# A change to a kernel

A Trainium2 kernel in raw Bass for eight cores. Each change is traced through the code before it is run; then its result is given, and at the end why.

## The inputs

The reference program's inputs, by name, type and shape, before any split over the cores:

~~~text
x: float32 [32, 128, 128]
ctx_1024: float32 [32, 77, 128]
g_xattn: float32 [2]
g_ffn: float32 [2]
L0_xattn_Wq: float32 [128, 128]
L0_xattn_Wkv: float32 [128, 256]
L0_xattn_Wo: float32 [128, 128]
L0_xattn_bo: float32 [128]
L0_ffn_W_enc: float32 [128, 256]
L0_ffn_b_enc: float32 [256]
L0_ffn_W_s2c: float32 [256, 64]
L0_ffn_b_s2c: float32 [64]
L0_ffn_Wr: float32 [64, 8]
L0_ffn_br: float32 [8]
L0_ffn_W1: float32 [8, 64, 128]
L0_ffn_b1: float32 [8, 128]
L0_ffn_W2: float32 [8, 128, 64]
L0_ffn_b2: float32 [8, 64]
L0_ffn_W_c2s: float32 [64, 256]
L0_ffn_b_c2s: float32 [256]
L0_ffn_W_dec: float32 [256, 128]
L0_ffn_b_dec: float32 [128]
L0_ffn_ln_g: float32 [128]
L0_ffn_ln_b: float32 [128]
L1_xattn_Wq: float32 [128, 128]
L1_xattn_bq: float32 [128]
L1_xattn_Wk: float32 [128, 128]
L1_xattn_bk: float32 [128]
L1_xattn_Wv: float32 [128, 128]
L1_xattn_bv: float32 [128]
L1_ffn_Wg: float32 [8, 128]
L1_ffn_routing_bias: float32 [8]
L1_ffn_W1: float32 [8, 341, 128]
L1_ffn_W2: float32 [8, 341, 128]
L1_ffn_W3: float32 [8, 128, 341]
L1_ffn_Ws1: float32 [341, 128]
L1_ffn_Ws2: float32 [341, 128]
L1_ffn_Ws3: float32 [128, 341]
~~~

## The kernel

This version passes the check below. Parts that the changes do not touch are left out, as marked.

~~~python
from contextlib import ExitStack
import numpy as np
import concourse.bass as bass
from concourse import mybir
CORES = 8
BATCHES, T, S, D = 32, 128, 77, 128
B = BATCHES // CORES
NB = 2
G = B // NB
GT = NB * T
AT, AS = B * T, B * S
HEADS = 16
HD = D // HEADS
NQ = 4
QUADS = HEADS // NQ
QR = NQ * HD
UNITS = B * QUADS
VP = 3 * (HD + 1)
E0, K0, M0, EH0, H0 = 8, 2, 64, 128, 256
# ... lines 20 to 56 left out
        self.sem, self.per = sem, per
    def upto(self, g, k=None):
        return g * self.per + (self.per if k is None else k)
class Norm:
# ... lines 61 to 65 left out
        self.steps = signal(f"{name}_steps", 2 * n + 2)
        self.rows, self.turned, self.full, self.high, self.low = (
            signal(f"{name}_{stage}", n if stage == "rows" else 1) if stage in stages else None
            for stage in ("rows", "turned", "full", "high", "low"))
# ... lines 70 to 73 left out
    def vector_stat(self, nc, g, t):
        nc.vector.bn_stats(self.stats[:, g * self.n + t, :], self.tile(g, t)).then_inc(self.steps.sem, 1)
    def vector_moment(self, nc, dve, g, t):
        dve.wait_ge(self.steps.sem, self.steps.upto(g, t + 1))
        nc.vector.bn_aggr(self.mv[:, g * self.n + t, :], self.stats[:, g * self.n + t, :]).then_inc(self.steps.sem, 1)
    def vector_moments(self, nc, dve, g):
        for t in range(self.n):
            self.vector_stat(nc, g, t)
        for t in range(self.n):
            self.vector_moment(nc, dve, g, t)
    def pool_inverse(self, nc, pool, g, exponent):
        v, y = (self.work[:, k, g * self.n:(g + 1) * self.n] for k in (0, 2))
        pool.wait_ge(self.steps.sem, self.steps.upto(g, 2 * self.n))
        nc.gpsimd.tensor_scalar(v, self.mv[:, g * self.n:(g + 1) * self.n, 1], 1.0, EPS, ALU.mult, ALU.add)\
            .then_inc(self.steps.sem, 1)
        pool.wait_ge(self.steps.sem, self.steps.upto(g, 2 * self.n + 1))
        nc.gpsimd.tensor_tensor(y, v, exponent[:, 0:self.n], ALU.pow).then_inc(self.steps.sem, 1)
# ... lines 91 to 127 left out
class Router:
    def __init__(self, signal, sb, name, k, tri, ident, extra, by_tanh):
        self.by_tanh = by_tanh
        self.plan = (0, "halve", 1, "invert", 2, "less", "square", "fourth", 3, 4, 5, 6, 7) if by_tanh else range(8)
# ... lines 132 to 142 left out
        self.logits = signal(f"{name}_logits", 1)
        self.steps = signal(f"{name}_steps", 9)
# ... lines 145 to 147 left out
        self.ranks = signal(f"{name}_ranks", 2)
# ... lines 149 to 169 left out
    def scalar_exp(self, nc, act, g):
        act.wait_ge(self.steps.sem, self.steps.upto(g, 2))
        if self.by_tanh:
            nc.scalar.activation(self.ex[:, :, :], self.d[:, :, :], ACT.Tanh, scale=TANH_SCALE).then_inc(self.exp.sem, 1)
        else:
            nc.scalar.activation(self.ex[:, :, :], self.d[:, :, :], ACT.Exp).then_inc(self.exp.sem, 1)
    def vector_gates(self, nc, dve, g):
        for i in self.plan:
            self.vector_step(nc, dve, g, i)
    def vector_step(self, nc, dve, g, i):
# ... lines 180 to 207 left out
        elif i == 6:
# ... lines 209 to 213 left out
            nc.vector.tensor_tensor(self.parts[:, :, 0:E0].bitcast(F32R), self.em[:, :, :], self.wide(self.tot), ALU.mult)\
                .then_inc(self.steps.sem, 1)
        else:
            n = self.n
            dve.wait_ge(self.steps.sem, self.steps.upto(g, 8))
            nc.vector.tensor_tensor(self.parts[:, :, n:n + E0].bitcast(F32R), self.d[:, :, :], self.parts[:, :, 0:E0],
                                    ALU.subtract).then_inc(self.steps.sem, 1)
    def tensor_turn(self, nc, pe, g, bank):
        pe.wait_ge(self.steps.sem, self.steps.upto(g))
# ... lines 223 to 225 left out
    def scalar_keep(self, nc, act, g, bank, out):
        act.wait_ge(self.turned.sem, self.turned.upto(g))
        nc.scalar.copy(out, bank[:, 0:GT]).then_inc(self.ready.sem, 1)
# ... lines 229 to 236 left out
def build(nc, x_d, ctxt_d, gates_d, wa_d, rows_d, const_d, ws_d, wf_d, wl_d, sel0_d, sel1_d, w1_d, w2_d, w3_d, out_d):
    with ExitStack() as ctx:
        def sb(name, shape, dt=F32):
            return ctx.enter_context(nc.sbuf_tensor(name, shape, dt))
# ... lines 241 to 257 left out
        exponent = sb("exponent", [128, B])
        sel0 = sb("sel0", [128, E0 * 128], F32R)
        banks = [ctx.enter_context(nc.psum_tensor(f"bank_{n}", [128, 512], F32)) for n in range(8)]
# ... lines 261 to 284 left out
        sel0_zeroed, parts_zeroed, sel1_zeroed, rows_zeroed = (
# ... lines 286 to 289 left out
        f_xn = sb("f_xn", [T, G, NB, D])
        f_xt = sb("f_xt", [D, G, GT])
# ... lines 292 to 296 left out
        c32 = sb("c32", [128, GT])
        cs = sb("cs", [128, G, GT], F32R)
        gt0 = sb("gt0", [128, G, GT], F32R)
# ... lines 300 to 306 stand in the diff
        bias_made, bias_ready = signal("bias_made"), signal("bias_ready", 2)
        enc_made, enc_tanh = signal("enc_made"), signal("enc_tanh", 2)
        c_made, c_full, c_high, c_ready, l_made = (signal(n) for n in ("c_made", "c_full", "c_high", "c_ready", "l_made"))
        z_made, g_made, r_ready, hp_ready, y_made = (
            signal(n, E0) for n in ("z_made", "g_made", "r_ready", "hp_ready", "y_made"))
        ys_high, ys_ready, m_made, d_made = (signal(n) for n in ("ys_high", "ys_ready", "m_made", "d_made"))
        m_tanh, dn_ready, f_bias, f_done = signal("m_tanh", 2), signal("dn_ready", NB), signal("f_bias"), signal("f_done", NB)
        bqs, bvt = sb("bqs", [128, 1]), sb("bvt", [128, D])
        kt, v1 = sb("kt", [D, AS]), sb("v1", [S, AT])
# ... lines 316 to 318 left out
        a_norm = Norm(signal, sb, "a_norm", G, NB, lambda g, t: x[:, g * NB + t, :], "rows", "turned", "full")
        b_norm = Norm(signal, sb, "b_norm", G, NB, lambda g, t: x[:, g * NB + t, :], "rows", "turned", "full", "high",
                      "low")
        router1 = Router(signal, sb, "router1", K1, cc("tri"), ident, 1, True)
        small_ready = signal("small_ready", 4)
        k1_made, k1_ready, v1_made, v1_ready = (signal(n) for n in ("k1_made", "k1_ready", "v1_made", "v1_ready"))
# ... lines 325 to 334 left out
        a0_norm = Norm(signal, sb, "a0_norm", 1, B, lambda g, t: x[:, t, :], "rows")
# ... lines 336 to 340 left out
        qz_zeroed, qz_ready = signal("qz_zeroed"), signal("qz_ready")
        s_full, s_max, ss_ready, t_full, p1_ready, pv_done = (
            signal(n) for n in ("s_full", "s_max", "ss_ready", "t_full", "p1_ready", "pv_done"))
# ... lines 344 to 349 stand in the diff
            wa = sb0("wa", [D, NA_COLS])
            xn = sb0("xn", [T, B, D])
            xt = sb0("xt", [D, AT])
# ... lines 353 to 355 left out
            kb = sb0("kb", [D, NQ, B, S])
            vr1 = sb0("vr1", [S, AT])
            vx = sb0("vx", [S, B, HEADS, VP], BF16)
# ... lines 359 to 365 left out
        with ExitStack() as l1:
            def sb1(name, shape, dt=F32):
                return l1.enter_context(nc.sbuf_tensor("l1_" + name, shape, dt))
            w3 = sb1("w3", [128, W1C])
            sel1 = sb1("sel1", [128, W1C], F32R)
            od = sb1("od", [D, GT])
            a_xn, b_xn = sb1("a_xn", [T, NB, D]), sb1("b_xn", [T, NB, D])
            a_xt = sb1("a_xt", [D, GT])
# ... lines 374 to 383 stand in the diff
        bank_s, bank_t, bank_o, bank_w, bank_m = banks[0:2], banks[2:4], banks[4:6], banks[6], banks[7]
        bank_z, bank_g, bank_y, bank_c = banks[0:2], banks[2:4], banks[4], banks[5]
        bank_f = [banks[7], banks[6]]
        bank_p, bank_r = banks[7], banks[6]
        bank_q = [banks[4:6], [banks[7], banks[6]]]
        bank_h1, bank_h2, bank_gate, bank_d = banks[0:2], banks[2:4], banks[4], banks[5:7]
# ... lines 390 to 410 left out
        def after_attention0(engine):
            engine.wait_ge(w_done.sem, B)
            engine.wait_ge(x_done.sem, B)
            engine.wait_ge(p2_ready.sem, UNITS)
            engine.wait_ge(ot_ready.sem, B)
# ... lines 416 to 418 left out
        with nc.Block() as block:
            @block.sync
            def _(sp_):
# ... lines 422 to 452 left out
                sp_.wait_ge(stored.sem, 16 * G)
            @block.gpsimd
            def _(pool):
                def second_part(u):
                    pool.wait_ge(p1_ready.sem, u + 1)
                    if u >= 4:
                        pool.wait_ge(pv_done.sem, u - 3)
                    nc.gpsimd.tensor_tensor(p2[:, u % 4, :], p32[:, u % 2, :], p1[:, u % 4, :], ALU.subtract)\
                        .then_inc(p2_ready.sem, 1)
                def piece_low_(i):
                    pool.wait_ge(piece_high.sem, i + 1)
                    nc.gpsimd.tensor_tensor(piece(low_of, i), came(i), piece(high_of, i).bitcast(F32), ALU.subtract)\
                        .then_inc(piece_low.sem, 1)
                def ffn_bias(g):
                    pool.wait_ge(gl_ready.sem, 1)
                    pool.wait_ge(f_norm.rows.sem, f_norm.rows.upto(g))
                    nc.gpsimd.tensor_tensor(xh_of(g), xh_of(g), gl[:, 1:2, :].to_broadcast([T, NB, D]), ALU.add)\
                        .then_inc(f_bias.sem, 1)
                def attention_bias(g):
                    pool.wait_ge(small_ready.sem, 4)
                    pool.wait_ge(a_norm.rows.sem, a_norm.rows.upto(g))
                    nc.gpsimd.tensor_tensor(xh_of(g), xh_of(g),
                                            bvt.rearrange("p (o d) -> p o d", o=1).to_broadcast([T, NB, D]), ALU.add)\
                        .then_inc(a_bias.sem, 1)
                nc.gpsimd.memset(exponent[:, :], -0.5).then_inc(exponent_set.sem, 1)
# ... lines 478 to 487 left out
                pool.wait_ge(a0_norm.rows.sem, B)
                nc.gpsimd.memset(sel0[:, :].bitcast(F32), 0.0).then_inc(sel0_zeroed.sem, 1)
                nc.gpsimd.memset(router0.parts[:, :, :], 0.0).then_inc(parts_zeroed.sem, 1)
                nc.gpsimd.memset(router1.parts[:, :, :], 0.0).then_inc(parts_zeroed.sem, 1)
# ... lines 492 to 496 left out
                pool.wait_ge(v_third.sem, 1)
                for u in range(UNITS):
# ... lines 499 to 532 stand in the diff
                def exps(u):
                    act.wait_ge(t_full.sem, u + 1)
                    if u >= 2:
                        act.wait_ge(p2_ready.sem, u - 1)
                    nc.scalar.activation(p32[:, u % 2, :], bank_t[u % 2][0:S, :], ACT.Exp)
                    if u >= 4:
                        act.wait_ge(pv_done.sem, u - 3)
                    nc.scalar.activation(p1[:, u % 4, :], bank_t[u % 2][0:S, :], ACT.Exp).then_inc(p1_ready.sem, 1)
                def turned(b):
                    act.wait_ge(on_turned.sem, b + 1)
                    nc.scalar.copy(ot[:, b % 2, :], bank_w[:, 0:T]).then_inc(ot_ready.sem, 1)
                def piece_high_(i):
                    act.wait_ge(piece_in[i % RING].sem, 16 * (i // RING + 1))
                    nc.scalar.copy(piece(high_of, i), came(i)).then_inc(piece_high.sem, 1)
                def front_turned(g):
                    f_norm.scalar_full(nc, act, g, bank_f[g], f_xt[:, g, :])
                def front_tanh(g):
# ... lines 550 to 552 left out
                    if g:
                        act.wait_ge(c_made.sem, g)
# ... lines 555 to 557 left out
                def front_input(g):
                    act.wait_ge(c_made.sem, g + 1)
                    if g == 0:
                        act.wait_ge(bias_ready.sem, 2)
                    if g:
                        act.wait_ge(l_made.sem, g)
# ... lines 564 to 569 stand in the diff
                    router0.scalar_keep(nc, act, g, bank_f[g], gt0[:, g, :])
                def relu(n):
                    act.wait_ge(z_made.sem, n + 1)
                    if n >= 2:
                        act.wait_ge(hp_ready.sem, n - 1)
                    nc.scalar.activation(r[:, n % 2, :], bank_z[n % 2][:, 0:GT], ACT.Relu, bias=wcol("b1", n % E0, 1))\
                        .then_inc(r_ready.sem, 1)
                def tail_high(g):
                    act.wait_ge(y_made.sem, y_made.upto(g))
                    if g:
                        act.wait_ge(m_made.sem, g)
                    nc.scalar.copy(ys[:, :], bank_y[:, 0:GT]).then_inc(ys_high.sem, 1)
                def tail_tanh(g):
                    act.wait_ge(m_made.sem, g + 1)
                    if g:
                        act.wait_ge(d_made.sem, g)
                    for i in range(2):
                        nc.scalar.activation(tm[:, i, :], bank_c[:, i * GT:(i + 1) * GT], ACT.Tanh,
                                             bias=half_b[:, 2 + i:3 + i], scale=0.5).then_inc(m_tanh.sem, 1)
# ... lines 589 to 592 left out
                def a_queries(g):
# ... lines 594 to 610 left out
                def a_turned(g):
# ... lines 612 to 614 left out
                    nc.scalar.copy(pt[:, :], bank_r[0:S, 0:GT]).then_inc(pt_ready.sem, 1)
# ... lines 616 to 622 left out
                def silu(n):
# ... lines 624 to 626 left out
                    nc.scalar.activation(si[:, n % 2, :], bank_h1[n % 2][:, 0:GT], ACT.Silu).then_inc(si_ready.sem, 1)
                def output(g):
# ... lines 629 to 631 left out
                    nc.scalar.copy(od[:, :], bank_d[g][:, 0:GT]).then_inc(od_ready.sem, 1)
# ... lines 633 to 645 left out
                nc.scalar.copy(vx_parts[:, :, :, 0, 0:HD], bank_w[0:S, :].rearrange(heads, b=B, h=HEADS))\
                    .then_inc(v_part.sem, 1)
                act.wait_ge(v_rest.sem, 1)
                nc.scalar.copy(vx_parts[:, :, :, 1, 0:HD], vr1.rearrange(heads, b=B, h=HEADS)).then_inc(v_part.sem, 1)
                for u in range(UNITS):
                    exps(u)
                    if u == 2:
                        act.wait_ge(small_in.sem, 32)
                        nc.scalar.activation(tg[:, :], g_raw[:, :], ACT.Tanh).then_inc(gate_tanh.sem, 1)
# ... lines 655 to 730 stand in the diff
                    if n == CH:
                        b_keep(1)
# ... lines 733 to 736 left out
            def _(dve):
# ... lines 738 to 756 left out
                def output_sum(b):
                    dve.wait_ge(pv_done.sem, QUADS * (b + 1))
# ... lines 759 to 777 left out
                def front_rows(g):
                    f_norm.vector_rows(nc, dve, g, f_xn[:, g, :, :])
                def front_input_low(g):
                    dve.wait_ge(c_full.sem, g + 1)
                    dve.wait_ge(c_high.sem, g + 1)
                    low = cs[M0:128, g, :]
                    nc.vector.tensor_tensor(low, c32[M0:128, :], low.bitcast(F32), ALU.subtract).then_inc(c_ready.sem, 1)
                def front_logits(g):
                    dve.wait_ge(l_made.sem, g + 1)
                    router0.vector_logits(nc, dve, g, bank_f[g], wcol("br"))
                    router0.vector_shift(nc, dve, g)
                def gated0(n):
                    dve.wait_ge(r_ready.sem, n + 1)
                    dve.wait_ge(g_made.sem, n + 1)
                    if n >= 3:
                        dve.wait_ge(y_made.sem, n - 2)
                    nc.vector.tensor_tensor(hp[:, n % 3, :], bank_g[n % 2][:, 0:GT], r[:, n % 2, :], ALU.mult)\
                        .then_inc(hp_ready.sem, 1)
                def tail_low(g):
                    dve.wait_ge(ys_high.sem, g + 1)
                    nc.vector.tensor_tensor(ys[M0:128, :], bank_y[M0:128, 0:GT], ys[M0:128, :].bitcast(F32), ALU.subtract)\
                        .then_inc(ys_ready.sem, 1)
                def tail_centre(g, t):
                    dve.wait_ge(gl_ready.sem, 1)
                    if g:
                        dve.wait_ge(f_done.sem, f_done.upto(g - 1))
                    dve.wait_ge(d_norm.steps.sem, d_norm.steps.upto(g, NB + t + 1))
                    nc.vector.scalar_tensor_tensor(out=dn[:, t, :], in0=bank_dec[g][:, t * D:(t + 1) * D],
                                                   scalar=d_norm.mean(g, t), in1=gl[:, 0, :], op0=ALU.subtract,
                                                   op1=ALU.mult).then_inc(dn_ready.sem, 1)
                def tail_add(g):
                    dve.wait_ge(d_norm.steps.sem, d_norm.steps.upto(g))
                    dve.wait_ge(dn_ready.sem, dn_ready.upto(g))
                    dve.wait_ge(f_bias.sem, g + 1)
                    for t in range(NB):
                        nc.vector.scalar_tensor_tensor(out=x[:, g * NB + t, :], in0=dn[:, t, :],
                                                       scalar=d_norm.inverse(g, t), in1=x[:, g * NB + t, :],
                                                       op0=ALU.mult, op1=ALU.add).then_inc(f_done.sem, 1)
                def a_norm_(g):
                    dve.wait_ge(f_done.sem, f_done.upto(g))
                    a_norm.vector_moments(nc, dve, g)
                def a_rows(g):
                    if g:
                        dve.wait_ge(a_norm.turned.sem, g)
                    a_norm.vector_rows(nc, dve, g, a_xn[:, :, :])
# ... lines 823 to 875 left out
                def b_logits(g):
                    dve.wait_ge(l1_made.sem, g + 1)
                    router1.vector_logits(nc, dve, g, bank_p, lcol("rb"))
                    router1.vector_shift(nc, dve, g)
# ... lines 880 to 903 left out
                def rows0(t):
                    nc.vector.tensor_scalar(xn[:, t, :], x[:, t, :], a0_norm.mean(0, t), a0_norm.inverse(0, t),
                                            ALU.subtract, ALU.mult).then_inc(a0_norm.rows.sem, 1)
# ... lines 907 to 913 left out
                def quad_queries(c, g):
                    rows = slice(c * QR, (c + 1) * QR)
# ... lines 916 to 925 left out
                dve.wait_ge(a0_norm.steps.sem, a0_norm.steps.upto(0))
# ... lines 927 to 943 left out
                for u in range(UNITS):
# ... lines 945 to 965 left out
                    if u == 2 * QUADS + 1:
                        dve.wait_ge(wl_in.sem, 16)
                        dve.wait_ge(parts_zeroed.sem, 2)
                        nc.vector.memset(router1.parts[:, :, E1:E1 + 1], 1.0).then_inc(small_ready.sem, 1)
                        nc.vector.memset(router1.parts[:, :, 2 * E1 + 1:2 * E1 + 2], 0.0).then_inc(small_ready.sem, 1)
                        nc.vector.tensor_scalar(bqs[:, :], lcol("bq"), D ** -0.5, None, ALU.mult)\
                            .then_inc(small_ready.sem, 1)
# ... lines 973 to 1024 stand in the diff
                        router1.vector_step(nc, dve, 1, k)
                    product(n)
                    if n == G * CH - 2:
                        gated1(n - 1)
# ... lines 1029 to 1059 stand in the diff
                    if n == 19:
                        b_low(1)
                    if n == 20:
                        b_logits(1)
                    for k in router_steps[1:]:
                        router1.vector_step(nc, dve, 1, k)
# ... lines 1066 to 1069 left out
            def _(pe):
                def keep_warm(bank, n):
                    for _ in range(n):
                        nc.tensor.matmul(bank[:, :], idle[:, 0:128], idle[:, :], start=True, stop=True)
# ... lines 1074 to 1085 left out
                def turn(u):
                    pe.wait_ge(ss_ready.sem, u + 1)
                    if u == 0:
                        pe.wait_ge(xt_ready.sem, G)
# ... lines 1090 to 1094 left out
                def weigh(u):
# ... lines 1096 to 1108 left out
                    last.then_inc(pv_done.sem, 1)
# ... lines 1110 to 1122 left out
                def front_turn(g):
                    f_norm.tensor_turn(nc, pe, g, bank_f[g], f_xn[:, g, :, :], ident)
                def front_encode(g):
                    pe.wait_ge(f_norm.full.sem, g + 1)
# ... lines 1127 to 1135 left out
                def front_input(g):
                    pe.wait_ge(enc_tanh.sem, enc_tanh.upto(g))
                    for i in range(2):
                        last = nc.tensor.matmul(bank_f[g][:, 0:GT], half_weights("s2c", i), te[:, i, :], start=i == 0,
                                                stop=i == 1)
                    last.then_inc(c_made.sem, 1)
# ... lines 1142 to 1150 left out
                def keys():
                    pe.wait_ge(wl_in.sem, 16)
                    pe.wait_ge(ss_ready.sem, UNITS)
                    nc.tensor.matmul(bank_s[0][:, 0:AS], lcol("k"), ctxt[:, :], start=True, stop=True)\
                        .then_inc(k1_made.sem, 1)
                def values():
                    for b in range(B):
                        last = nc.tensor.matmul(bank_s[1][0:S, b * D:(b + 1) * D], ctxt[:, b * S:(b + 1) * S], lcol("v"),
                                                start=True, stop=True)
                    last.then_inc(v1_made.sem, 1)
                def front_logits(g):
                    pe.wait_ge(c_full.sem, g + 1)
                    pe.wait_ge(c_high.sem, g + 1)
                    for t in range(NB):
                        last = nc.tensor.matmul(bank_f[g][:, t * E0:(t + 1) * E0], c32[:, t * T:(t + 1) * T],
                                                wcol("wr"), start=True, stop=True)
                    last.then_inc(l_made.sem, 1)
                def front_gates(g):
                    router0.tensor_turn(nc, pe, g, bank_f[g])
                def hidden(n):
# ... lines 1171 to 1176 left out
                    if n == 1:
                        pe.wait_ge(v1_ready.sem, 1)
# ... lines 1179 to 1184 left out
                def spread_gate0(n):
# ... lines 1186 to 1188 left out
                    if e == 0:
                        pe.wait_ge(router0.ready.sem, g + 1)
                    if n >= 2:
                        pe.wait_ge(hp_ready.sem, n - 1)
                    nc.tensor.matmul(bank_g[n % 2][:, 0:GT], sel0[:, e * 128:(e + 1) * 128], gt0[:, g, :], start=True,
                                     stop=True).then_inc(g_made.sem, 1)
                def expert_out(n):
                    g, e = divmod(n, E0)
                    if e == 0:
                        if g == 0:
                            pe.wait_ge(piece_low.sem, small)
# ... lines 1200 to 1205 left out
                    pe.wait_ge(hp_ready.sem, n + 1)
                    nc.tensor.matmul(bank_y[:, 0:GT], we2[:, e * 2 * M0:(e + 1) * 2 * M0], hp[:, n % 3, :], start=False,
# ... lines 1208 to 1213 left out
                        last = nc.tensor.matmul(bank_c[:, i * GT:(i + 1) * GT], high, ys[:, :], start=False, stop=True)
                    last.then_inc(m_made.sem, 1)
                def tail_decode_rows(g):
# ... lines 1217 to 1223 stand in the diff
                def tail_decode(g):
                    for i in range(2):
                        pe.wait_ge(m_tanh.sem, m_tanh.upto(g, i + 1))
                        for t in range(NB):
                            last = nc.tensor.matmul(bank_dec[g][:, t * D:(t + 1) * D], tm[:, i, t * T:(t + 1) * T],
                                                    half_weights("dec", i), start=False, stop=i == 1 and t == NB - 1,
# ... lines 1230 to 1239 stand in the diff
                    nc.tensor.matmul(bank_p[:, 0:GT], lcol("q"), a_xt[:, :], start=True, stop=True)\
                        .then_inc(q1_made.sem, 1)
                def a_scores(g):
                    pe.wait_ge(q1_ready.sem, g + 1)
                    if g:
                        pe.wait_ge(router1.logits.sem, g)
                    for t in range(NB):
                        b = g * NB + t
                        last = nc.tensor.matmul(bank_p[:, t * S:(t + 1) * S], qt[:, t * T:(t + 1) * T],
                                                kt[:, b * S:(b + 1) * S], start=True, stop=True)
                    last.then_inc(s_made.sem, 1)
                def a_turn_weights(g):
# ... lines 1252 to 1255 left out
                    if g == 0:
                        pe.wait_ge(router0.ready.sem, G)
                    else:
                        pe.wait_ge(router1.ready.sem, g)
# ... lines 1260 to 1262 left out
                def a_attend(g):
# ... lines 1264 to 1269 left out
                def b_turn(g):
                    b_norm.tensor_turn(nc, pe, g, bank_r, b_xn, ident)
                def b_logits(g):
                    pe.wait_ge(b_norm.full.sem, g + 1)
                    for t in range(NB):
                        last = nc.tensor.matmul(bank_p[:, t * E1:(t + 1) * E1], x32[:, t * T:(t + 1) * T], lcol("wg"),
                                                start=True, stop=True)
                    last.then_inc(l1_made.sem, 1)
                def b_gates(g):
                    pe.wait_ge(b_norm.low.sem, g + 1)
                    router1.tensor_turn(nc, pe, g, bank_r)
                def w_of(high, low, c):
                    return high[:, c * 128:(c + 1) * 128], low[:, c * 128:(c + 1) * 128]
                def up(n):
                    g, c = n // CH, ORDER[n]
                    if n % CH == 0:
                        pe.wait_ge(b_norm.low.sem, g + 1)
                    part = small + 2 * PART_ORDER.index(c * PARTS // CH)
                    if n < CH:
                        pe.wait_ge(piece_low.sem, part + 1)
# ... lines 1290 to 1297 stand in the diff
                        .then_inc(h1_made.sem, 1)
                    if n >= 2:
                        if n < G * CH - 1:
# ... lines 1301 to 1306 left out
                def spread_gate1(n):
# ... lines 1308 to 1310 left out
                    if c == 0:
                        if g == 0:
                            pe.wait_ge(sel1_in.sem, 16)
                            pe.wait_ge(ys_ready.sem, G)
                        pe.wait_ge(router1.ready.sem, g + 1)
                    if gate_count(n) > 1:
                        pe.wait_ge(ag_ready.sem, gate_count(n) - 1)
                    nc.tensor.matmul(bank_gate[:, 0:GT], sel1[:, c * 128:(c + 1) * 128], gt1[:, g, :], start=True,
# ... lines 1319 to 1324 stand in the diff
                    c = ORDER[n]
                    nc.tensor.matmul(bank_d[g][:, 0:GT], w3[:, c * 128:(c + 1) * 128], ag[:, n % 4, :], start=i == 0,
                                     stop=i == CH - 1).then_inc(down_made.sem, 1)
                def turn_output(g):
                    pe.wait_ge(od_ready.sem, g + 1)
                    pe.wait_ge(router1.logits.sem, G)
                    if g:
                        pe.wait_ge(x_out.sem, g)
                    for t in range(NB):
                        last = nc.tensor.transpose(bank_p[:, t * D:(t + 1) * D], od[:, t * T:(t + 1) * T], ident)
# ... lines 1335 to 1343 left out
                def turn_queries(g):
                    for t in range(NB):
                        pe.wait_ge(a0_norm.rows.sem, g * NB + t + 1)
# ... lines 1347 to 1367 left out
                for u in range(UNITS):
# ... lines 1369 to 1373 left out
                    if u >= TAIL:
                        weigh(u - TAIL)
# ... lines 1376 to 1379 left out
                    if u == 2 * QUADS:
                        biases()
                turn(UNITS - 2)
# ... lines 1383 to 1474 stand in the diff
                    if n == 19:
                        b_logits(1)
                    if n == CH:
# ... lines 1478 to 1480 left out
                for n in range(G * CH - DOWN_LAG, G * CH):
# ... lines 1482 to 1485 left out
def _constants():
# ... lines 1487 to 1508 left out
    sel1 = np.zeros((2 * n1, W1C), np.float32)
# ... lines 1510 to 1512 left out
def _pack(at, total, parts, rows=128):
# ... lines 1514 to 1519 left out
def _weights(i):
# ... lines 1521 to 1523 left out
    const, sel0, sel1 = _constants()
    rows = lambda v: np.broadcast_to(v.reshape(1, -1), (128, v.size))
# ... lines 1526 to 1569 left out
~~~

## The check

Each version is built for the chip and then run in the instruction-level simulator with its race detector on. The run must end, and the outputs must be finite and agree with the reference within bounds. A version can fail by a data race, a semaphore race, a deadlock, NaN or inf, wrong values, a read of memory that it has not written, or a refusal by the build. The simulator fills memory that was never written with NaN and refuses most reads of bytes that still belong to an earlier tile.

## Change 1, to the kernel above

~~~diff
--- before.py
+++ after.py
@@ -300,7 +300,7 @@
         ys = sb("ys", [128, GT], F32R)
         dn = sb("dn", [T, NB, D])
         f_norm = Norm(signal, sb, "f_norm", G, NB, lambda g, t: x[:, g * NB + t, :], "rows", "turned", "full")
-        bank_dec = [banks[7], banks[3]]
+        bank_dec = [banks[7], banks[7]]
         d_norm = Norm(signal, sb, "d_norm", G, NB, lambda g, t: bank_dec[g][:, t * D:(t + 1) * D])
         router0 = Router(signal, sb, "router0", K0, cc("tri"), ident, 0, False)
         halves, gl_ready = signal("halves", 2), signal("gl_ready")
@@ -344,6 +344,9 @@
         p2_ready = signal("p2_ready")
         o_sum, o_rec, on_ready, on_turned, ot_ready, w_done, x_done = (
             signal(n) for n in ("o_sum", "o_rec", "on_ready", "on_turned", "ot_ready", "w_done", "x_done"))
+        si, gated = sb("si", [128, 2, GT]), sb("gated", [128, 7, GT])
+        ab, ag = gated[:, 0:3, :], gated[:, 3:7, :]
+        r, hp = si, gated[:, 0:3, :]
         with ExitStack() as a0:
             def sb0(name, shape, dt=F32):
                 return a0.enter_context(nc.sbuf_tensor("a0_" + name, shape, dt))
@@ -374,10 +377,6 @@
             qt, x32 = sb1("qt", [D, GT]), sb1("x32", [D, GT])
             ss1, ex1 = sb1("ss1", [T, NB, S]), sb1("ex1", [T, NB, S])
             pt = sb1("pt", [S, GT])
-            si = sb1("si", [128, 2, GT])
-            gated = sb1("gated", [128, 7, GT])
-            ab, ag = gated[:, 0:3, :], gated[:, 3:7, :]
-            r, hp = si, gated[:, 0:3, :]
         high_of = {"ws": wsh, "w1": w1h, "w2": w2h}
         low_of = {"ws": wsl, "w1": w1l, "w2": w2l}
         small, after_w2 = len(SMALL), len(SMALL) + 2 * PARTS
@@ -499,34 +498,37 @@
                     second_part(u)
                     if u == UNITS - 4:
                         f_norm.pool_inverse(nc, pool, 0, exponent)
-                for i in range(small):
-                    if i == small - 1:
-                        f_norm.pool_inverse(nc, pool, 1, exponent)
-                    piece_low_(i)
-                    if i == 1:
-                        pool.wait_ge(pv_done.sem, UNITS)
-                        nc.gpsimd.memset(sel1[:, :].bitcast(F32), 0.0).then_inc(sel1_zeroed.sem, 1)
-                ffn_bias(0)
+                        pool.wait_ge(f_norm.rows.sem, f_norm.rows.upto(0))
+                piece_low_(0)
+                piece_low_(1)
+                pool.wait_ge(pv_done.sem, UNITS)
+                nc.gpsimd.memset(sel1[:, :].bitcast(F32), 0.0).then_inc(sel1_zeroed.sem, 1)
                 after_attention0(pool)
                 pool.wait_ge(sel1_zeroed.sem, 1)
                 nc.gpsimd.dma_start(sel1[0:2 * (E1 + 1), :], sel1_d.bitcast(F32R)).then_inc(sel1_in.sem, 16)
-                piece_low_(small)
+                pool.wait_ge(router0.steps.sem, router0.steps.upto(0))
+                piece_low_(2)
+                f_norm.pool_inverse(nc, pool, 1, exponent)
+                ffn_bias(0)
                 ffn_bias(1)
-                for i in range(small + 1, small + 3):
+                for i in range(small, small + 2):
                     piece_low_(i)
                 d_norm.pool_inverse(nc, pool, 0, exponent)
+                pool.wait_ge(f_done.sem, f_done.upto(0))
+                a_norm.pool_inverse(nc, pool, 0, exponent)
+                attention_bias(0)
+                piece_low_(small + 2)
                 piece_low_(small + 3)
-                a_norm.pool_inverse(nc, pool, 0, exponent)
-                for i in range(small + 4, after_w2 - 2):
-                    piece_low_(i)
-                attention_bias(0)
                 b_norm.pool_inverse(nc, pool, 0, exponent)
+                pool.wait_ge(b_norm.rows.sem, b_norm.rows.upto(0))
+                piece_low_(small + 4)
                 d_norm.pool_inverse(nc, pool, 1, exponent)
-                pool.wait_ge(router1.ranks.sem, router1.ranks.upto(0))
-                piece_low_(after_w2 - 2)
+                pool.wait_ge(f_done.sem, f_done.upto(1))
+                piece_low_(small + 5)
                 a_norm.pool_inverse(nc, pool, 1, exponent)
                 attention_bias(1)
-                piece_low_(after_w2 - 1)
+                piece_low_(small + 6)
+                piece_low_(small + 7)
                 b_norm.pool_inverse(nc, pool, 1, exponent)
             @block.scalar
             def _(act):
@@ -564,6 +566,8 @@
                         act.wait_ge(c_ready.sem, g)
                     nc.scalar.activation(c32[:, :], bank_f[g][:, 0:GT], ACT.Identity, bias=c_bias[:, :])\
                         .then_inc(c_full.sem, 1)
+                def front_high(g):
+                    act.wait_ge(c_made.sem, g + 1)
                     nc.scalar.activation(cs[:, g, :], bank_f[g][:, 0:GT], ACT.Identity, bias=c_bias[:, :])\
                         .then_inc(c_high.sem, 1)
                 def front_keep(g):
@@ -655,76 +659,84 @@
                         act.wait_ge(wf_in.sem, 16)
                         nc.scalar.mul(half_w[:, :], wf[:, WF["s2c"][0]:WF["dec"][1]], 0.5).then_inc(halves.sem, 1)
                         nc.scalar.mul(half_b[:, :], wf[:, WF["b_enc"][0]:WF["b_c2s"][1]], 0.5).then_inc(halves.sem, 1)
+                    if u in (9, 12, 13):
+                        piece_high_((9, 12, 13).index(u))
                     if u in (2 * QUADS - 1, 3 * QUADS - 1):
                         turned(u // QUADS - 1)
+                    if u == UNITS - 2:
+                        front_turned(0)
                     if u == 6:
                         act.wait_ge(bias_made.sem, 1)
                         nc.scalar.activation(c_bias[:, :], bank_m[:, 0:1], ACT.Identity, bias=wcol("b_s2c"))\
                             .then_inc(bias_ready.sem, 1)
                         nc.scalar.copy(dec_row[:, :], bank_m[:, 2:2 + D]).then_inc(bias_ready.sem, 1)
-                front_turned(0)
                 turned(B - 2)
                 front_tanh(0)
-                piece_high_(0)
                 front_input(0)
-                piece_high_(1)
+                front_high(0)
                 turned(B - 1)
                 act.wait_ge(k1_made.sem, 1)
                 nc.scalar.activation(kt[:, :], bank_s[0][:, 0:AS], ACT.Identity, bias=lcol("bk")).then_inc(k1_ready.sem, 1)
-                piece_high_(2)
+                router0.scalar_exp(nc, act, 0)
+                act.wait_ge(v1_made.sem, 1)
+                nc.scalar.copy(v1[:, :], bank_s[1][0:S, :]).then_inc(v1_ready.sem, 1)
                 nc.scalar.mul(gl.rearrange("p a d -> p (a d)"), wf[:, WF["ln_g"][0]:WF["ln_b"][1]], tg[:, 2:3])\
                     .then_inc(gl_ready.sem, 1)
-                act.wait_ge(v1_made.sem, 1)
-                nc.scalar.copy(v1[:, :], bank_s[1][0:S, :]).then_inc(v1_ready.sem, 1)
-                router0.scalar_exp(nc, act, 0)
-                piece_high_(small)
-                after_attention0(act)
                 relu(0)
                 front_keep(0)
-                front_turned(1)
                 relu(1)
-                front_tanh(1)
+                piece_high_(small)
                 for e in range(2, E0):
                     relu(e)
-                    if e == 4:
-                        front_input(1)
-                    if e in (3, 6):
-                        piece_high_(small + e // 3)
+                    if e == 3:
+                        front_turned(1)
+                    if e == 5:
+                        piece_high_(small + 1)
+                    if e == 6:
+                        front_tanh(1)
                 tail_high(0)
+                front_input(1)
+                tail_tanh(0)
+                front_high(1)
+                piece_high_(small + 2)
                 router0.scalar_exp(nc, act, 1)
-                piece_high_(small + 3)
-                tail_tanh(0)
-                relu(E0)
-                front_keep(1)
-                relu(E0 + 1)
-                for e in range(2, E0):
-                    relu(E0 + e)
-                    if e % 3 == 0:
-                        piece_high_(small + 3 + e // 3)
+                after_attention0(act)
                 a_turned_rows(0)
                 a_queries(0)
-                tail_high(1)
+                relu(E0)
+                relu(E0 + 1)
+                front_keep(1)
                 a_exps(0)
+                relu(E0 + 2)
                 a_turned(0)
-                tail_tanh(1)
-                for i in range(small + 6, after_w2):
-                    piece_high_(i)
+                relu(E0 + 3)
+                piece_high_(small + 3)
+                relu(E0 + 4)
+                relu(E0 + 5)
+                piece_high_(small + 4)
+                relu(E0 + 6)
+                relu(E0 + 7)
                 nc.scalar.activation(table[:, :], tg[:, 0:1], ACT.Silu)
                 b_high(0)
+                tail_high(1)
                 router1.scalar_exp(nc, act, 0)
                 for n in range(G * CH):
                     silu(n)
-                    if n == 9:
+                    if n == 0:
+                        tail_tanh(1)
+                    if n == 10:
                         a_exps(1)
                     if n == 21:
                         router1.scalar_exp(nc, act, 1)
+                    if n in (1, 5, 9):
+                        piece_high_(small + 5 + n // 4)
                     if n == 3:
                         b_keep(0)
-                    if n == 6:
+                    if n == 7:
                         a_turned_rows(1)
-                    if n == 7:
+                    if n == 8:
                         a_queries(1)
-                    if n == 11:
+                    if n == 12:
                         a_turned(1)
                     if n == 18:
                         b_high(1)
@@ -973,52 +985,51 @@
                         dve.wait_ge(gate_tanh.sem, 1)
                         nc.vector.tensor_scalar(bvt[:, :], lcol("bv"), tg[:, 1:2], None, ALU.mult)\
                             .then_inc(small_ready.sem, 1)
+                front_rows(0)
                 output(B - 2)
-                front_rows(0)
                 residual0(B - 2)
                 output(B - 1)
+                front_logits(0)
                 front_input_low(0)
-                front_logits(0)
+                router0.vector_gates(nc, dve, 0)
                 residual0(B - 1)
                 front_norm(1)
-                router0.vector_gates(nc, dve, 0)
-                front_rows(1)
-                after_attention0(dve)
                 for e in range(E0):
                     gated0(e)
-                    if e == 5:
-                        front_input_low(1)
+                    if e == 1:
+                        front_rows(1)
                 tail_low(0)
-                front_logits(1)
-                router0.vector_gates(nc, dve, 1)
                 dve.wait_ge(d_made.sem, 1)
                 d_norm.vector_moments(nc, dve, 0)
                 for t in range(NB):
                     tail_centre(0, t)
-                for e in range(E0):
-                    if e == 3:
-                        tail_add(0)
-                        a_norm_(0)
-                    if e == 6:
-                        a_rows(0)
-                    gated0(E0 + e)
+                tail_add(0)
+                a_norm_(0)
+                front_input_low(1)
+                front_logits(1)
+                after_attention0(dve)
+                a_rows(0)
+                router0.vector_gates(nc, dve, 1)
                 a_shift(0)
-                tail_low(1)
+                gated0(E0)
                 a_totals(0)
+                gated0(E0 + 1)
+                gated0(E0 + 2)
                 a_residual(0)
                 b_norm_(0)
-                dve.wait_ge(d_made.sem, G)
-                d_norm.vector_moments(nc, dve, 1)
+                gated0(E0 + 3)
+                gated0(E0 + 4)
                 b_rows(0)
-                for t in range(NB):
-                    tail_centre(1, t)
+                for e in range(5, E0):
+                    gated0(E0 + e)
                 b_low(0)
+                tail_low(1)
                 b_logits(0)
                 router1.vector_step(nc, dve, 0, router1.plan[0])
                 for n in range(G * CH):
                     if 2 <= n < G * CH - 1:
                         gated1(n - 2)
-                    if n == 10:
+                    if n == 11:
                         a_invert(1)
                     router_steps = router1.plan[slice(*ROUTER_STEPS.get(n, (0, 0)))]
                     for k in router_steps[:1]:
@@ -1029,31 +1040,31 @@
                     if n == 0:
                         for k in router1.plan[1:6]:
                             router1.vector_step(nc, dve, 0, k)
+                    if n == 1:
+                        for k in router1.plan[6:]:
+                            router1.vector_step(nc, dve, 0, k)
+                    if n == 2:
+                        dve.wait_ge(d_made.sem, G)
+                        d_norm.vector_moments(nc, dve, 1)
+                        for t in range(NB):
+                            tail_centre(1, t)
+                    if n == 3:
                         tail_add(1)
-                    if n == 1:
-                        dve.wait_ge(f_done.sem, f_done.upto(1))
-                        for t in range(NB):
-                            a_norm.vector_stat(nc, 1, t)
-                            router1.vector_step(nc, dve, 0, router1.plan[6 + t])
-                        for t in range(NB):
-                            a_norm.vector_moment(nc, dve, 1, t)
-                            router1.vector_step(nc, dve, 0, router1.plan[8 + t])
-                        for k in router1.plan[10:]:
-                            router1.vector_step(nc, dve, 0, k)
-                    if n == 5:
+                        a_norm_(1)
+                    if n == 6:
                         a_rows(1)
-                    if n == 8:
+                    if n == 9:
                         a_shift(1)
-                    if n == 9:
+                    if n == 10:
                         a_halve()
                         a_invert(0)
-                    if n == 10:
+                    if n == 11:
                         a_unfold()
-                    if n == 11:
+                    if n == 12:
                         a_totals(1)
-                    if n == 12:
+                    if n == 13:
                         a_residual(1)
-                    if n == 13:
+                    if n == 14:
                         b_norm_(1)
                     if n == 17:
                         b_rows(1)
@@ -1217,7 +1228,7 @@
                     if g == 0:
                         pe.wait_ge(router0.ready.sem, 1)
                     else:
-                        pe.wait_ge(hp_ready.sem, G * E0)
+                        pe.wait_ge(router1.logits.sem, 1)
                     for t in range(NB):
                         nc.tensor.matmul(bank_dec[g][:, t * D:(t + 1) * D], one_row[:, :], dec_row[:, :], start=t == 0,
                                          stop=False, skip_group_check=True)
@@ -1230,10 +1241,7 @@
                                                     skip_group_check=True)
                     last.then_inc(d_made.sem, 1)
                 def a_turn(g):
-                    if g == 0:
-                        pe.wait_ge(dn_ready.sem, dn_ready.upto(0))
-                    else:
-                        pe.wait_ge(router1.logits.sem, g)
+                    pe.wait_ge(dn_ready.sem, dn_ready.upto(g))
                     a_norm.tensor_turn(nc, pe, g, bank_p, a_xn, ident)
                 def a_queries(g):
                     pe.wait_ge(a_norm.full.sem, g + 1)
@@ -1290,8 +1298,6 @@
                     if n == 0:
                         pe.wait_ge(r_ready.sem, G * E0)
                         pe.wait_ge(hp_ready.sem, G * E0)
-                    if n == 1:
-                        pe.wait_ge(dn_ready.sem, dn_ready.upto(G - 1))
                     if n >= 2:
                         pe.wait_ge(si_ready.sem, n - 1)
                     split_product(nc, bank_h1[n % 2][:, 0:GT], *w_of(w1h, w1l, c), xh1[:, g, :], xl1[:, g, :], True, True)\
@@ -1319,6 +1325,8 @@
                                      stop=True).then_inc(gate_made.sem, 1)
                 def down(n):
                     g, i = divmod(n, CH)
+                    if n == 0:
+                        pe.wait_ge(m_tanh.sem, m_tanh.upto(1))
                     if n < CH:
                         pe.wait_ge(w3_in[ORDER[n] * PARTS // CH].sem, 16)
                     wait_chunk(pe, n)
@@ -1383,92 +1391,90 @@
                 weigh(UNITS - 5)
                 turn(UNITS - 1)
                 weigh(UNITS - 4)
+                front_turn(0)
                 keep_warm(bank_s[1], 1)
                 weigh(UNITS - 3)
-                front_turn(0)
                 out_turn(B - 2)
-                weigh(UNITS - 2)
                 front_encode(0)
                 out_project(B - 2)
+                keys()
+                weigh(UNITS - 2)
+                front_input(0)
                 weigh(UNITS - 1)
-                keep_warm(bank_s[1], 1)
-                front_input(0)
+                values()
+                front_logits(0)
                 out_turn(B - 1)
-                keys()
-                front_logits(0)
+                hidden(0)
+                keep_warm(bank_t[0], 2)
                 out_project(B - 1)
-                values()
-                keep_warm(bank_t[0], 6)
-                hidden(0)
+                hidden(1)
+                keep_warm(bank_t[0], 4)
                 front_gates(0)
-                hidden(1)
                 keep_warm(bank_t[0], 1)
-                front_turn(1)
                 spread_gate0(0)
                 spread_gate0(1)
-                front_encode(1)
-                for e in range(E0):
-                    if e >= 2:
-                        hidden(e)
-                        spread_gate0(e)
-                    if e >= 2:
-                        expert_out(e - 2)
-                    if e == 2:
-                        front_input(1)
+                for e in range(2, E0):
+                    if e == 4:
+                        front_turn(1)
+                    if e == 6:
+                        front_encode(1)
+                    hidden(e)
+                    spread_gate0(e)
+                    expert_out(e - 2)
                 for n in range(E0 - 2, E0):
                     expert_out(n)
-                front_logits(1)
-                hidden(E0)
-                hidden(E0 + 1)
-                keep_warm(bank_p, 4)
+                front_input(1)
                 tail_spikes(0)
                 tail_decode_rows(0)
                 keep_warm(bank_y, 2)
                 tail_decode(0)
+                front_logits(1)
+                keep_warm(bank_y, 8)
+                hidden(E0)
+                hidden(E0 + 1)
+                a_turn(0)
+                keep_warm(bank_y, 1)
+                a_queries(0)
                 keep_warm(bank_y, 2)
+                a_scores(0)
                 front_gates(1)
-                keep_warm(bank_y, 2)
-                for e in range(E0):
-                    if e >= 2:
-                        hidden(E0 + e)
+                keep_warm(bank_y, 1)
+                for e in range(2):
                     spread_gate0(E0 + e)
-                    if e >= 2:
-                        expert_out(E0 + e - 2)
-                a_turn(0)
-                expert_out(2 * E0 - 2)
-                a_queries(0)
-                expert_out(2 * E0 - 1)
-                a_scores(0)
-                keep_warm(bank_z[0], 1)
-                a_turn_weights(0)
+                for e in range(2, E0):
+                    hidden(E0 + e)
+                    spread_gate0(E0 + e)
+                    if e == 3:
+                        a_turn_weights(0)
+                    expert_out(E0 + e - 2)
+                    if e == 4:
+                        a_attend(0)
+                b_turn(0)
+                for n in range(E0 - 2, E0):
+                    expert_out(E0 + n)
+                b_logits(0)
                 tail_spikes(1)
-                keep_warm(bank_z[0], 1)
-                a_attend(0)
-                tail_decode_rows(1)
-                tail_decode(1)
-                keep_warm(bank_z[0], 10)
-                b_turn(0)
-                keep_warm(bank_z[0], 2)
-                b_logits(0)
                 for n in range(G * CH):
                     up(n)
                     if n == G * CH - 2:
                         spread_gate1(n - 1)
-                    if n < 4:
-                        keep_warm(bank_d[0], 2)
+                    if n == 0:
+                        tail_decode_rows(1)
+                    if n == 1:
+                        tail_decode(1)
                     if n >= DOWN_LAG:
                         down(n - DOWN_LAG)
                     if n == 3:
                         b_gates(0)
-                    if n == 6:
+                    if n == 7:
                         a_turn(1)
-                    if n == 7:
+                    if n == 8:
                         a_queries(1)
-                    if n == 8:
+                    if n == 9:
                         a_scores(1)
-                    if n == 11:
+                    if n == 12:
                         a_turn_weights(1)
-                    if n == 12:
+                    if n == 13:
                         a_attend(1)
                     if n == 18:
                         b_turn(1)
~~~

### Trace

1. Hunks in order.
- `bank_dec` becomes bank 7 for both groups; `si`, `gated` leave `sb1` for a stack below `a0`.
- Pool: a `f_norm.rows` wait in the unit loop, pieces and biases reordered.
- Scalar: `front_input` loses its `cs` half to `front_high`; pieces 0 to 2 move to u = 9, 12, 13; `front_turned(0)` to u = 14; later steps reordered.
- Vector: reordered; `a_norm_(1)` no longer interleaved.
- Tensor: `tail_decode_rows(1)` waits on `router1.logits`, `a_turn` on `dn_ready`, `up(1)` loses a wait, `down(0)` gains one; group 1 attention moves one trip later.

2. Memory of `si` and `gated`. They take 2·256·4 = 2 KiB and 7·256·4 = 7 KiB. They were the last printed `sb1` names; now both `a0` and `l1` start above them. `w3` and `sel1` keep the same offset against the `a0` tensors, so `pool.wait_ge(pv_done.sem, UNITS)` guards the same overlay. `relu(0)` may now precede `after_attention0(act)`, since `r` no longer shares bytes with `a0`. The first l1 writes on Scalar (`a_turned_rows(0)`) and Vector (`a_rows(0)`) still stand behind `after_attention0`. The peak grows by up to 9 KiB if `a0` is the larger stack; the total cannot be formed.

3. Pool's new wait at u = UNITS - 4 = 12. Can it close a cycle? Pool has done `second_part(12)`, so `p2_ready` is 13, then the inverse, then waits for `front_rows(0)`, which Vector reaches after its unit loop.
- The printed demands: `exps(13)` needs `p2_ready` 12, `exps(14)` 13, `exps(15)` 14. `turn(15)` reuses bank_t[1], read by `exps(13)`: available. `weigh(12)` runs on 13.
- The last Vector unit needs scores, not `exps(15)`, as far as printed. Then `front_rows(0)` runs, and pool and `front_turn(0)` both go on.
- Scalar at u = 14 waits in `front_turned(0)` before `exps(15)`; Tensor reaches `front_turn(0)` after `weigh(12)`, needing nothing of unit 15 beyond `turn(15)`. No cycle.

4. Onward: `weigh(13)` needs `p2_ready` 14, from the released pool. `out_turn(2)` needs `output(2)`, which needs `pv_done` 12, that is `weigh(11)`. `out_project(2)` needs `turned(2)`, after `exps(15)`, whose `p2_ready` 14 and `pv_done` 12 are met. `front_input(0)` needs `front_tanh(0)`, next on Scalar.

5. Pieces 0 to 2 are made high before pool's `piece_low_(0)`. Scalar waits `piece_in[i % RING]`. A ring of at least three slots lets all three load without a low part being finished. `RING` and the sync loads are left out; that cannot be decided.

6. `hidden(0)` and `hidden(1)` now surround `out_project(3)`. Pool does `piece_low_(0)` and `(1)` before `after_attention0`, but `piece_low_(2)` behind it, and that needs `w_done` 4. `expert_out(0)` asks for `small` = 3 pieces and stands after `out_project(3)`: fine. `hidden`'s own piece wait is left out. `hidden(1)` wants `v1_ready`; Scalar gets there after `router0.scalar_exp(0)`, which needs Vector's `front_logits(0)`, ahead of `residual0(3)`. No printed cycle.

7. `front_high`. `cs[:, g, :]` is indexed by group, so nothing is overwritten. Both readers of the bank wait: Tensor's `front_logits` waits `c_full` and `c_high`, Vector's `front_input_low` the same. For g = 1, Scalar runs `front_input(1)`, `tail_tanh(0)`, `front_high(1)`. `tail_tanh(0)` needs `m_made` 1 from `tail_spikes(0)`, which precedes Tensor's `front_logits(1)`. `c32` is rewritten only after `l_made` 1 and `c_ready` 1.

8. Group 0 FFN with group 1's front. Scalar waits `front_turned(1)` after `relu(3)`; Tensor issues `front_turn(1)` at e = 4 before `hidden(4)`. It needs `front_rows(1)`, placed after `gated0(1)`, which needs pool's `pool_inverse(1)`, behind `piece_low_(2)` (piece high since u = 13). `front_encode(1)` at e = 6 finds `full` made after `relu(3)`, and `front_tanh(1)` follows `relu(6)`. These close.

9. Bank 7, group 0. `tail_decode_rows(0)` waits `router0.ready` 1. Vector centres from the bank, giving `dn_ready` 2; `a_turn(0)` waits `dn_ready.upto(0)` = 2. `keep_warm(bank_y, 2)` between rows and decode touches bank 4, so its clearing of written-bits misses bank 7; the Trainium skill's PSUM page limits a first matmul's clearing to one bank.

10. Bank 7, group 1. `b_logits(0)` is read by Vector, which raises `router1.logits`; at n = 0 `pe.wait_ge(router1.logits.sem, 1)` guards the new rows. `up(1)` lies between rows and decode and writes bank_h1[1]. `tail_decode(1)` at n = 1 waits `m_tanh` 3 and 4, from Scalar after `silu(0)`. Vector at n = 2 waits `d_made` 2 and centres. `a_turn(1)` at n = 7 waits `dn_ready` 4. The removed wait in `up(1)` guarded bank 3, which decode no longer uses.

11. Bank 5. `down(0)` writes bank_c, which `tail_tanh(1)` reads. `tail_decode(1)` at n = 1 has already waited `m_tanh` 4, which closes it, and the new `m_tanh.upto(1)` = 4 asks for the same; the reads precede their increments on completion.

12. The mixed group 1 loop. `spread_gate0(11)` needs `hp_ready` 10, `gated0(9)`, which comes after `a_totals(0)`; `a_totals(0)` needs `a_exps(0)`, before `relu(10)` on Scalar. `a_attend(0)` at e = 4 follows `expert_out(10)`, needing `hp_ready` 11, and `gated0(10)` precedes `a_residual(0)`. At e = 7 `spread_gate0(15)` needs `hp_ready` 14, so `b_rows(0)` must not need `b_turn`. It needs pool's `b_norm` inverse, behind `piece_low_(6)`, whose high part follows `relu(11)`. `relu(11)` needs `hp_ready` 10. Closed.

13. `tail_low(1)` follows `b_low(0)`; Scalar does `b_high(0)`, then `tail_high(1)`. `tail_high(1)` needs `y_made` 16, and `expert_out(15)` follows `b_turn(0)` without waiting on Vector's `b_low`. `tail_spikes(1)` follows. Closed.

14. Main loop. Vector n = 3 `tail_add(1)` needs pool's `d_norm` inverse, behind `piece_low_(7)`, high after `relu(13)`. Pool then waits `f_done` 4, made there. Pieces 8, 9, 10 come at n = 1, 5, 9, since `small + 5 + n // 4` gives +5, +6, +7; pool covers all eight. `a_rows(1)` at 6 precedes `a_turn(1)` at 7, queries 8, scores 9, shift 9, exps 10, halve 10, invert 10 and 11, weights 12, attend and residual 13: all moved by one together.

15. Shared `steps` semaphores: group 1 statistics start only after group 0's rows or adds on Vector, which waited for pool's increments, so no count mixes. `router0`'s group 0 gates precede group 1's logits on the same queue.

16. Weighing. No printed line gives a fault. The riskiest new access is `tail_decode_rows(1)` in bank 7 amid `bank_p` traffic, closed by the `router1.logits` and `dn_ready.upto(g)` waits. What remains is unseen: `RING`, `hidden`'s piece wait and the space of `a0`. The forecast is a pass; a deadlock would be the next likeliest result.

Verdict before the run: it passes the check (chance of passing: 77 in 100).

### Result

The version passed the check. It also gave the right result on a Trainium2 chip.

## Why change 1 passed

A near version deadlocked:

~~~text
DeadlockException: Deadlock detected!
simulate(): machine quiescent with 13 timeline(s) still parked — deadlock:
  Core 0: DVE waits for PE, PE waits for PL, PL waits for DVE.
  Core 0: DVE is stuck at I-1226 (EventSemaphore, just before kernel.py:901): h2_made (Sem208) is 14 and must be >= 15. PE I-2389 (Matmult, kernel.py:232) would add 1, but comes 2 instructions after I-2387, where PE is stuck; 33 more instructions would add to it.
  Core 0: PE is stuck at I-2387 (Matmult, kernel.py:230): piece_low (Sem121) is 10 and must be >= 11. PL I-240 (TensorTensor, kernel.py:463) would add 1, but comes 3 instructions after I-235, where PL is stuck.
[cut]
~~~

From that version to this one:

~~~diff
--- before.py
+++ after.py
@@ -529,7 +529,6 @@
                 attention_bias(1)
                 piece_low_(small + 6)
+                piece_low_(small + 7)
                 b_norm.pool_inverse(nc, pool, 1, exponent)
-                pool.wait_ge(b_norm.rows.sem, b_norm.rows.upto(1))
-                piece_low_(small + 7)
             @block.scalar
             def _(act):
~~~

One place that a reordering can break is the last weight piece on Pool. PE's `up(n)` for group 0 waits `piece_low`. Its printed wait, `part + 1`, asks for 10 at most, since `part` is `small` plus an even number up to 6; the wait for 11 that the message shows is among the lines left out. The count 11 is reached by `piece_low_(small + 7)`, index 10 with `small` = 3. Pool runs its queue in program order, so nothing ahead of that piece may need a Vector step that itself needs the piece.

Here `piece_low_(small + 7)` stands before `b_norm.pool_inverse(nc, pool, 1, exponent)`. Ahead of it `attention_bias(1)` needs `a_rows(1)`, at Vector n = 6. The high part comes at Scalar n = 9. Both come before n = 14.

The near version put the piece after that inverse and a rows wait. The inverse waits for `b_norm_(1)`, which Vector reaches at n = 14 after `product(n)`; the rows wait needs `b_rows(1)`, at n = 17.

The message shows DVE at `h2_made` 14 of 15, likely `product(14)`; PE at `piece_low` 10 of 11; and PL, waiting for DVE, 3 instructions before the missing increment, likely at the inverse. That closes DVE, PE, PL.

The rule comes from the code and the message: no in-order queue may place work a peer needs behind a wait on a step, of that peer or of another engine, that itself comes only after that work. The kernel before the change also had `piece_low_(after_w2 - 1)` ahead of that inverse. The version passed on a chip as well.

The trace in hindsight. One remark is false, and the verdict does not rest on it: step 7 calls Tensor's `front_logits` and Vector's `front_input_low` readers of the bank. The first reads `c32` and writes `bank_f[g]`, and the second reads `c32` and `cs`; the reads of the bank there are Scalar's two activations. The waits that step 7 names are real. Step 14 came nearest to the fault of the near version: it placed pieces 8, 9 and 10 at Scalar n = 1, 5 and 9 and noted that Pool covers all eight. It did not set `piece_low_(small + 7)` against the PE wait in `up` or against `b_norm_(1)` at n = 14, so the risk that the near version shows was left untested. Step 16 named bank 7 as the riskiest access instead.

Step 5 rested on the unseen `RING`, step 6 on the unseen `hidden` wait, and step 2 could not form the space total. The pass settles these three for this version.

To carry over. When pieces of work are reordered on an in-order queue among waits for another engine, check for each piece the first consumer that needs it, and that no wait ahead of it depends on a step behind that consumer.
